# A change to a kernel

A Trainium2 kernel in raw Bass. Each change is traced through the code before it is run; then its result is given, and at the end why.

## The inputs

From the reference program:

~~~python
kernel_name = 'mk_gnn_resnorm_d2_gnn_r8_248d2e'
~~~

The reference program's inputs, by name, type and shape:

~~~text
x: float32 [6250, 256]
src: int32 [200000]
dst: int32 [200000]
edge_type_6: int32 [200000]
edge_type_64: int32 [200000]
L0_gnn_query_emb: float32 [256]
L0_gnn_Wq: float32 [256, 256]
L0_gnn_bq: float32 [256]
L0_gnn_Wk: float32 [256, 256]
L0_gnn_bk: float32 [256]
L0_gnn_Wv: float32 [256, 256]
L0_gnn_bv: float32 [256]
L0_gnn_rel_w: float32 [64, 64]
L0_gnn_Wo: float32 [256, 256]
L0_gnn_bo: float32 [256]
L0_gnn_gamma: float32 [256]
L0_gnn_beta: float32 [256]
L1_gnn_W: float32 [6, 256, 256]
L1_gnn_b: float32 [6, 256]
L1_gnn_in_proj_w: float32 [768, 256]
L1_gnn_in_proj_b: float32 [768]
L1_gnn_attn_out_w: float32 [256, 256]
L1_gnn_attn_out_b: float32 [256]
L1_gnn_proj_w: float32 [256, 256]
L1_gnn_proj_b: float32 [256]
~~~

## The kernel

This version passes the check below. Parts that the changes do not touch are left out, as marked.

~~~python
from contextlib import ExitStack
import concourse.bass as bass
from concourse import mybir
ALU = mybir.AluOpType
# ... lines 5 to 10 stand in the diff
P = 128
N = 6250
E = 200000
D = 256
H = 4
HD = D // H
R6 = 6
# ... lines 18 to 21 left out
BIG = float(2 ** 100)
EPS = 1e-5
NB = -(-N // P)
# ... lines 25 to 33 left out
WN = 21
WR = WN * R6
SBW = 12
# ... lines 37 to 39 left out
IW = 304
C1 = 128
CHUNKS4 = 25
# ... lines 43 to 48 stand in the diff
assert N == NU * UN and K1 >= E // C1 + NW
GB0, GB1 = -(-(NQ + 1) // P), -(-(NW + 1) // P)
class Scope:
# ... lines 52 to 56 left out
    def sb(self, name, shape, dt=F32):
        return self.ctx.enter_context(self.nc.sbuf_tensor(f"{self.tag}_{name}", shape, dt))
    def ps(self, name, shape, dt=F32):
        return self.ctx.enter_context(self.nc.psum_tensor(f"{self.tag}_{name}", shape, dt))
    def sem(self, name):
        if not self.give_back:
            return self.ctx.enter_context(self.nc.semaphore(f"{self.tag}_{name}"))
        self.sems.append(self.nc.alloc_semaphore(f"{self.tag}_{name}"))
        return self.sems[-1]
# ... lines 66 to 70 left out
        self.sem, self.n = sem, 0
# ... lines 72 to 75 left out
def past(i, n):
    return not isinstance(i, int) or i >= n
def prepare_phase(nc, a, t):
# ... lines 79 to 86 stand in the diff
        slot = s.sb("slot", [P, NW], I32)
        ubase = s.sb("ubase", [1, NU, 2], I32)
        seq = s.sb("seq", [P, GB1])
        part = s.sb("part", [P, GB1])
        part_i = s.sb("part_i", [P, GB1], I32)
        unit_i = s.sb("unit_i", [P, GB1], I32)
# ... lines 93 to 102 left out
        pad_i = s.sb("pad_i", [2, EPAD - E], I32)
        heads_i = s.sb("heads_i", [1, HEADS], I32)
# ... lines 105 to 107 left out
        pcol_i = s.sb("pcol_i", [P, 1], I32)
# ... lines 109 to 112 left out
        crow_i = s.sb("crow_i", [P, 2, GB1], I32)
        found_i = s.sb("found_i", [P, GB0 + GB1, 512], I32)
# ... lines 115 to 117 left out
        num_i = s.sb("num_i", [P, GB1 * P], I32)
        shr_i = s.sb("shr_i", [P, GB1 * P], I32)
# ... lines 120 to 125 left out
        step = s.sb("step", [P, G1])
        rng = [s.sb(f"rng{L}", [P, G1]) for L in range(2)]
        e0f = s.sb("e0f", [P, G1])
        e0i = [s.sb(f"e0i{L}", [P, G1], I32) for L in range(2)]
        rngneg = [s.sb(f"rngneg{L}", [P, G1]) for L in range(2)]
        rows_i = s.sb("rows_i", [P, G0, 4, P], I32)
# ... lines 132 to 137 left out
        chunk_f = s.sb("chunk_f", [P, G1])
        chunk_i = s.sb("chunk_i", [P, G1], I32)
        chunk_slot = s.sb("chunk_slot", [P, G1], U16)
# ... lines 141 to 145 left out
        uses = s.sb("uses", [P, G2], U16)
# ... lines 147 to 168 left out
        p_r = [s.ps(f"pr{i}", [P, 512]) for i in range(2)]
# ... lines 170 to 215 left out
        with nc.Block() as block:
            @block.vector
            def _(eng):
                v = nc.vector
                def link(ins):
                    eng.wait_ge(dve.sem, dve.up(ins))
                    return dve.n
# ... lines 223 to 245 left out
                def starts(L):
                    for g in range(GB[L]):
                        at = L * GB0 + g
                        eng.wait_ge(gathered[at], 16)
# ... lines 250 to 258 left out
                def visit_counts():
# ... lines 260 to 262 left out
                    link(v.tensor_scalar(shr_i[:, 0:NW], num_i[:, 0:NW], 7, None, ALU.logical_shift_right))
                    link(v.scalar_tensor_tensor(by_unit(off), by_unit(shr_i), float(C1), firsts(srow),
# ... lines 265 to 268 left out
                    link(v.tensor_tensor(by_unit(num_i), by_unit(junk), firsts(srow), ALU.subtract))
                    link(v.tensor_scalar(num_i[:, 0:NW], num_i[:, 0:NW], 7, None, ALU.logical_shift_right))
                    link(v.scalar_tensor_tensor(tiles[:, 0:NW], num_i[:, 0:NW], 1.0, tbeg[:, 0:NW],
                                                ALU.add, ALU.subtract))
                def chunk_ranges():
                    link(v.tensor_tensor(by_unit(srow), by_unit(sorted_start), firsts(sorted_start), ALU.subtract))
# ... lines 275 to 277 left out
                    link(v.tensor_tensor(ours_beg[:, :], ours_end[:, :], ours[:, :], ALU.subtract))
                def chunk_offsets():
                    link(v.scalar_tensor_tensor(off[:, 0:NW], srow[:, 0:NW], 1.0 / C1, tbeg[:, 0:NW],
                                                ALU.mult, ALU.subtract))
                    link(v.tensor_tensor(by_unit(off), by_unit(off),
                                         ours_beg[:, :].unsqueeze(2).to_broadcast([P, NU, SBW]), ALU.add))
                    link(v.tensor_tensor(doff[:, 0:NW - 1], off[:, 1:NW], off[:, 0:NW - 1], ALU.subtract))
                    link(v.tensor_tensor(srow[:, 0:NW], off[:, 0:NW], tbeg[:, 0:NW], ALU.add))
                def chunk_edges():
                    link(v.scalar_tensor_tensor(ours_edge[:, :], ours_beg[:, :], float(-C1),
                                                by_unit(sorted_start)[:, :, 0], ALU.mult, ALU.add))
                    link(v.tensor_tensor(ours_step[:, 0:NU - 1], ours_edge[:, 1:NU], ours_edge[:, 0:NU - 1],
                                         ALU.subtract))
                    link(v.tensor_scalar(past_f[:, :], step[:, 0:G2], 1.0, None, ALU.add))
                    link(v.memset(tiles[:, NW - 1:NW], float(2 * K1)))
                def places(g):
                    if g < G1:
                        link(v.scalar_tensor_tensor(junk[:, 0:NW - 1], tend[1][:, 0:NW - 1], step[:, g:g + 1],
                                                    doff[:, 0:NW - 1], ALU.is_le, ALU.mult,
                                                    accum_out=chunk_f[:, g:g + 1]))
                    if g < G2:
# ... lines 299 to 301 left out
                def first_of_rows():
                    link(v.scalar_tensor_tensor(edge_f[:, :], step[:, 0:G2], float(C1), edge_f[:, :],
                                                ALU.mult, ALU.add))
                    link(v.tensor_scalar(edge_f[:, :], edge_f[:, :], ours_edge[:, 0:1], float(E), ALU.add, ALU.min))
                    plan["edge"] = link(v.tensor_copy(edge_i[:, :], edge_f[:, :]))
                def last_uses(k):
                    link(v.tensor_scalar(junk[:, 0:NW], srow[:, 0:NW], past_f[:, k:k + 1], 0.0,
                                         ALU.subtract, ALU.min))
                    link(v.scalar_tensor_tensor(junk[:, 0:NW], tiles[:, 0:NW], -1.0, junk[:, 0:NW],
                                                ALU.mult, ALU.max, accum_out=uses_f[:, k:k + 1]))
                def chunk_lists():
# ... lines 313 to 321 stand in the diff
                    product()
                    link(v.tensor_copy(srow[:, 0:P * GB[L]], (p_b, p_rows)[L][:, 0:P * GB[L]]))
                    link(v.tensor_tensor(tiles[:, 0:nr], srow[:, 1:nr + 1], srow[:, 0:nr], ALU.subtract))
                    link(v.tensor_scalar(num_i[:, 0:nr], tiles[:, 0:nr], float(cs - 1), None, ALU.add))
                    link(v.tensor_scalar(shr_i[:, 0:nr], num_i[:, 0:nr], cs.bit_length() - 1, None,
                                         ALU.logical_shift_right))
                    link(v.tensor_scalar(tiles[:, 0:nr], shr_i[:, 0:nr], 1.0, None, ALU.max))
                def sort_units():
# ... lines 330 to 338 left out
                    for k, of in enumerate((off, tiles)):
# ... lines 340 to 343 left out
                    link(v.tensor_scalar(keycol[:, :], t.col[:, 0:1], float(UN), None, ALU.mult))
                    link(v.tensor_scalar(of_unit[:, 2, :], t.iota[0:NU, 0:SBW], float(WN), keycol[0:NU, 0:1],
                                         ALU.mult, ALU.add))
                    for k, to in enumerate((sorted_start, tiles, base)):
# ... lines 348 to 352 left out
                    link(v.memset(base[:, NW:NW + 1], float(-FAR)))
                    first = base[0:1, 0:NW].rearrange("p (u x) -> p u x", x=SBW)[:, :, 0]
                    for e in range(2):
                        link(v.tensor_scalar(ubase[:, :, e], first, float(e * SBW * WN // 2), None, ALU.add))
                def first_edges(L):
# ... lines 358 to 360 left out
                    link(v.tensor_tensor(tbeg[:, 0:nr], tend[L][:, 0:nr], tiles[:, 0:nr], ALU.subtract))
                    link(v.scalar_tensor_tensor(off[:, 0:nr], tbeg[:, 0:nr], float(-cs), begin[:, 0:nr],
                                                ALU.mult, ALU.add))
                    link(v.tensor_tensor(doff[:, 0:nr - 1], off[:, 1:nr], off[:, 0:nr - 1], ALU.subtract))
                    link(v.tensor_scalar(step[:, 0:gk], t.iota[:, 0:gk], float(P), t.col[:, 0:1], ALU.mult, ALU.add))
# ... lines 366 to 421 left out
                def make_rows(L, g):
                    rf = rows_f[g % 2]
                    of = rows_i[:, g % G0, :, :]
                    eng.wait_ge(rows_in[g % G0], 48 if L == 0 else 48 + 32 + (32 if g % G0 < G2 else 0) + 32 * (g // G0))
# ... lines 426 to 441 left out
                def take_rows(L, g):
                    product()
                    for dst, k in ((t.src0, 0),) if L == 0 else ((src1, 0), (row1, 1))[g >= G2:]:
                        link(v.tensor_copy(dst[:, P * g:P * g + P], p_rows[:, P * k:P * k + P]))
                    plan["taken", L, g] = dve.n
# ... lines 447 to 503 left out
            def _(eng):
                eng.iota(pcol_i[:, :], [[0, 1]], base=0, channel_multiplier=1).then_inc(iota_done, 2)
                eng.iota(t.iota_i[:, :], [[1, IW]], base=0, channel_multiplier=0).then_inc(iota_done, 2)
# ... lines 507 to 537 left out
                    eng.wait_ge(dve.sem, plan["read", 0, g])
# ... lines 539 to 545 left out
                    eng.wait_ge(dve.sem, plan["read", 1, g - G0])
# ... lines 547 to 556 left out
                eng.wait_ge(dve.sem, plan["taken", 1, G1 - 1])
# ... lines 558 to 562 left out
            def _(eng):
                STARTS, SPREAD, RANGES, ROWS = (8, 9), 21, (36, 67), (45, 76)
                def of_tables(n):
# ... lines 566 to 573 left out
                    for L in range(2):
                        at = n - RANGES[L]
                        if 0 <= at < len(batches(L)):
                            eng.wait_ge(dve.sem, plan["ranges", L, at])
                            if at:
                                eng.wait_ge(dve.sem, plan["range_taken", L, at - 1])
                            summed(at % 2, batches(L)[at][1])
                        at = n - ROWS[L]
                        if 0 <= at < GK[L]:
                            eng.wait_ge(dve.sem, plan["rows", L, at])
                            if at:
                                eng.wait_ge(dve.sem, plan["taken", L, at - 1])
# ... lines 586 to 588 left out
                def summed(d, many, to=p_b):
# ... lines 590 to 640 left out
            def _(eng):
# ... lines 642 to 661 left out
                def tile(i, par, first, rows):
# ... lines 663 to 677 left out
                    act(kv[par][:, :], p_kv[par][:, :], ACT.Copy).then_inc(kv_done, 1)
# ... lines 679 to 681 left out
                    act(rt[par][:, :, :].rearrange("p w c -> p (w c)"), p_r[par][0:R64, :],
                        ACT.Copy).then_inc(rt_done, 1)
                eng.wait_ge(rel_ps, 1)
                act(rel[:, :], p_r[0][:, 0:R64], ACT.Copy, scale=0.2).then_inc(rel_done, 1)
# ... lines 686 to 689 left out
            def _(eng):
# ... lines 691 to 703 left out
                def load(i, par, first, rows):
                    if not first:
                        eng.wait_ge(x_turned, i - 1)
                    eng.dma_start(x[par][0:rows, :], a["x"][bass.ds(i * P, rows), :]).then_inc(x_in[par], 16)
                    if past(i, 2):
                        store(i - 2, par)
                def store(i, par):
                    eng.wait_ge(kv_done, i + 1)
                    eng.sem_inc(t.sp_on, 1)
                    eng.dma_start(t.kv[bass.ds(i * P, P), :], kv[par][:, :]).then_inc(out_kv[par], 16)
# ... lines 714 to 738 left out
def attend_phase(nc, a, t):
    with ExitStack() as ctx:
        s = Scope(nc, ctx, "at", give_back=True)
        CH = 4
# ... lines 743 to 751 left out
        row = [s.sb(f"row{i}", [P, 2 * CH * C0], BF16) for i in range(4)]
        hot = [s.sb(f"hot{i}", [P, CH * C0]) for i in range(2)]
        col64 = s.sb("col64", [P, 1])
        half = s.sb("half", [P, 1])
# ... lines 756 to 806 left out
        with nc.Block() as block:
# ... lines 808 to 829 left out
            def _(eng):
# ... lines 831 to 843 left out
                def store(w, end, of):
# ... lines 845 to 847 left out
                    eng.dma_start(t.sums0[bass.ds(w * WQ, WQ), :].rearrange("n (h c) -> h n c", h=H),
                                  acc[:, bass.ds(of, 1), :].rearrange("p g c -> p (g c)")).then_inc(stored, 16)
# ... lines 850 to 895 left out
            def _(eng):
# ... lines 897 to 904 left out
                def scores(u, j):
# ... lines 906 to 909 left out
                    for c in range(CH):
                        o = CH * (j % 2) + c
                        at = slice(P * c, P * c + P)
# ... lines 913 to 948 left out
            def _(eng):
                act = nc.scalar.activation
                def load_rows(n, b):
                    if past(n, 4):
                        eng.wait_ge(hot_done, (n - 3) * 2)
                    at = bass.ds(n * 2 * CH * C0, 2 * CH * C0)
                    eng.dma_start(row[b][0:R64, :], t.rows0[1, at].partition_broadcast(R64)).then_inc(row_in[b], 16)
                    eng.dma_start(row[b][R64:P, :], t.rows0[0, at].partition_broadcast(P - R64)).then_inc(row_in[b], 16)
# ... lines 957 to 1013 left out
            def _(eng):
# ... lines 1015 to 1081 left out
                v.tensor_scalar(half[:, :], t.col[:, 0:1], float(R64), float(-R64), ALU.is_ge, ALU.mult).then_inc(setup, 1)
                eng.wait_ge(setup, 1)
                v.tensor_tensor(col64[:, :], half[:, :], t.col[:, 0:1], ALU.add).then_inc(setup, 1)
# ... lines 1085 to 1105 left out
def update_phase(nc, a, t):
    with ExitStack() as ctx:
        s = Scope(nc, ctx, "up")
        R = 3
        MASS, VALUES = 3 * VP - 1, (2 * VP - 1, VP + HD)
        wo, gamma, beta, bo, bv, wr, br = t.wo, t.gamma, t.beta, t.bo, t.bv, t.wr, t.br
# ... lines 1112 to 1129 left out
        y = [s.sb(f"y{i}", [P, D]) for i in range(R)]
        yg = s.sb("yg", [P, D])
        yb = s.sb("yb", [P, D])
# ... lines 1133 to 1139 stand in the diff
        p_x = s.ps("px", [P, 512])
        p_r = [s.ps(f"pr{i}", [P, 512]) for i in range(3)]
        w_in, x_in = t.uw_in, t.ux_in
# ... lines 1143 to 1149 left out
        y_done, x1_done = s.sem("y_done"), s.sem("x1_done")
        x1_out = [s.sem(f"x1_out{i}") for i in range(R)]
        xt_ps = s.sem("xt_ps")
# ... lines 1153 to 1160 stand in the diff
            with eng.Fori(3, NB // R) as k:
                for j in range(R):
                    body(k * R + j, j, k, P)
            body(NB - 1, 0, NB // R, N - (NB - 1) * P)
        assert NB % R == 1
        with nc.Block() as block:
# ... lines 1167 to 1176 stand in the diff
                    eng.dma_start(t.x1[bass.ds(i * P, P), :], x1[b][:, :]).then_inc(x1_out[b], 16)
                def tile(i, b, k, rows):
# ... lines 1179 to 1185 left out
                    if past(i, R):
                        eng.dma_start(x[b][0:rows, :], a["x"][bass.ds(i * P, rows), :]).then_inc(x_in[b], 16)
                    eng.dma_start(sums[b][:, 0:H * VP], t.sums0[bass.ds(i * P, P), :]).then_inc(x_in[b], 16)
                    if past(i, R):
                        eng.dma_start(vown[b][:, :].rearrange("p (b c) -> p b c", c=P),
                                      t.kv[bass.ds(i * P, P), :].rearrange("p (b c) -> p b c", c=P)[:, 0:4:3, :]
                                      ).then_inc(x_in[b], 16)
                        store(i - R, b)
                    if past(i, STORE):
                        store_rows(i - STORE, b)
                each(eng, tile)
                for i in range(NB - R, NB):
                    store(i, i % R)
                for j in range(NB - STORE, NB):
                    store_rows(j, j % R)
                for b in range(R):
                    eng.wait_ge(x1_out[b], 16 * ((NB + R - 1 - b) // R))
                    eng.wait_ge(tx_out[b], 16 * ((NB + R - 1 - b) // R))
            @block.gpsimd
            def _(eng):
                tt = nc.gpsimd.tensor_tensor
                def affine(i, b):
                    if past(i, 1):
                        eng.wait_ge(outer_step, i * 3 - 1)
                    eng.wait_ge(y_done, i * 2 + 2)
                    tt(yg[:, :], y[b][:, :], gamma[:, :], ALU.mult).then_inc(outer_step, 1)
# ... lines 1212 to 1214 left out
                    tt(yb[:, :], yg[:, :], beta[:, :], ALU.add).then_inc(outer_step, 1)
# ... lines 1216 to 1219 left out
                    tt(z2[b][:, :], yb[:, :], x[b][:, :], ALU.add).then_inc(outer_step, 1)
                def tile(i, b, k, rows):
                    eng.wait_ge(x_in[b], k * 48 + 48)
                    if past(i, R):
                        eng.wait_ge(z_done, i - R + 1)
# ... lines 1225 to 1233 stand in the diff
                    eng.wait_ge(msg_done, i + 1)
                    if past(i, R):
# ... lines 1236 to 1239 left out
                def tile(i, b, k, rows):
# ... lines 1241 to 1246 left out
                    if past(i, TURN):
                        turn_rows(i - TURN, b)
                    if past(i, TIMES):
                        for m in range(2):
                            relate_rows(i - TIMES, (b - TIMES) % R, m)
                    if not (isinstance(i, int) and i == NB - 1):
                        turn_message(i + 1, (b + 1) % R)
                    if past(i, TIMES):
                        relate_rows(i - TIMES, (b - TIMES) % R, 2)
# ... lines 1256 to 1262 left out
                def relate_rows(j, b, m):
                    if m == 0:
                        eng.wait_ge(xt_done, j + 1)
                    if past(j, 1):
                        eng.wait_ge(tx_done, j * 3 - 2 + m)
                    for k in range(2):
                        mm = eng.matmul(p_r[m][:, :], xt[b][:, k, :], wr[:, k, 512 * m:512 * m + 512],
# ... lines 1270 to 1274 left out
                for i in range(NB, NB + TIMES):
                    if i - TURN < NB:
                        turn_rows(i - TURN, (i - TURN) % R)
                    for m in range(3):
                        relate_rows(i - TIMES, (i - TIMES) % R, m)
            @block.scalar
            def _(eng):
# ... lines 1282 to 1285 left out
                def tile(i, b, k, rows):
# ... lines 1287 to 1293 left out
                    for h in range(2):
                        act(msg_t[b][:, h, :], p_t[b][:, P * h:P * h + P], ACT.Identity, bias=bv[:, h:h + 1]
# ... lines 1296 to 1301 stand in the diff
                        eng.wait_ge(tx_ps, (j - R) * 3 + 3)
                    act(xt[b][:, :, :].rearrange("p k n -> p (k n)"), p_x[:, 0:D], ACT.Copy).then_inc(xt_done, 1)
# ... lines 1304 to 1307 left out
                deviation(NB - 1, 0, var0, dev0)
                copy_rows(NB - 3, (NB - 3) % R)
# ... lines 1310 to 1315 stand in the diff
                def values(b):
                    whole = sums[b][:, :]
                    return bass.AP(tensor=whole.tensor, offset=whole.offset + 1,
# ... lines 1319 to 1344 left out
                def sum_rows(i, b):
                    eng.wait_ge(out_ps, i + 1)
                    eng.wait_ge(xb_done, i + 1)
                    if past(i, 1):
                        eng.wait_ge(y_done, i * 2)
# ... lines 1350 to 1361 left out
                def norm(i, m, out, of, dev_done, done):
# ... lines 1363 to 1365 left out
                    v.reciprocal(rdev[:, m:m + 1], dev[:, m:m + 1]).then_inc(done, 1)
                    yield
# ... lines 1368 to 1379 stand in the diff
                    if second:
                        moments(i - 2, 1, z2[b2], outer_step, i * 3 - 3)
                    next(row, None)
                    if first:
                        sum_rows(i - 1, b1)
                    next(row, None)
# ... lines 1386 to 1389 left out
                    next(row, None)
                    if first:
                        variance(i - 1, 0, y_done)
                    next(row, None)
# ... lines 1394 to 1398 left out
                    next(row, None)
                    if past(i - 1, R) and first:
                        eng.wait_ge(outer_step, (i - 1 - R) * 3 + 1)
                    mid = norm(i - 1, 0, y[b1], z, dev0, y_done) if first else iter(())
                    next(mid, None)
                    next(last, None)
# ... lines 1405 to 1411 stand in the diff
                    if rows < P:
                        eng.wait_ge(outer_step, (i - R) * 3 + 3)
# ... lines 1414 to 1418 left out
                each(eng, tile)
                stages(NB, NB % R, NB // R, False, True, True)
# ... lines 1421 to 1427 stand in the diff
        SN = SBW * WN
        SR = SBW * WR
        QP = 4 * WR
        HH = SN // 2
# ... lines 1432 to 1441 stand in the diff
        ends = s.sb("ends", [1, NW], U16)
        slot = s.sb("slot", [1, NW], I32)
# ... lines 1444 to 1451 stand in the diff
        out_b = s.sb("out_b", [P, 2])
        proj_b = s.sb("proj_b", [P, D])
# ... lines 1454 to 1463 left out
        x1 = s.sb("x1", [HH, 2, D])
        xb = s.sb("xb", [HH, 2, D])
# ... lines 1466 to 1473 left out
        shr = s.sb("shr", [P, WR])
        gt = [s.sb(f"gt{i}", [WR, GT]) for i in range(2)]
# ... lines 1476 to 1488 stand in the diff
        p_row = s.ps("prow", [P, 512])
        p_m = s.ps("pm", [P, 512])
# ... lines 1491 to 1494 left out
        x_in = [s.sem(f"x_in{i}") for i in range(XR // 4)]
        landed = s.sem("landed")
        hot = s.sem("hot")
        summed = s.sem("summed")
# ... lines 1499 to 1534 left out
        y_done = s.sem("y_done")
        y_out = s.sem("y_out")
# ... lines 1537 to 1565 left out
        with nc.Block() as block:
            @block.sync
            def _(eng):
# ... lines 1569 to 1583 left out
                eng.dma_start(uses[:, :], t.tables1[9][:, :]).then_inc(tables_in, 16)
                for j, of in enumerate((ends, slot, ubase)):
# ... lines 1586 to 1588 left out
                def store(w, end, of):
# ... lines 1590 to 1592 left out
                    eng.dma_start(t.agg[bass.ds(w * WR, WR), :], acc[:, bass.ds(of, 1), :].rearrange("p g c -> p (g c)")
                                  ).then_inc(stored, 16)
                def stores(n):
                    _, last = nc.values_load_multi_w_load_instructions(
                        ends[0:1, bass.ds(n * 6, 6)], engines=[mybir.EngineType.SP], min_val=1,
                        max_val=K1, skip_runtime_bounds_check_because=why)
                    _, of = nc.values_load_multi_w_load_instructions(
                        slot[0:1, bass.ds(n * 6, 6)], engines=[mybir.EngineType.SP], min_val=0,
                        max_val=AR - 1, skip_runtime_bounds_check_because=why)
# ... lines 1602 to 1608 left out
            def _(eng):
                eng.memset(one[:, :], 1.0).then_inc(made, 1)
                eng.wait_ge(made, 1)
                eng.affine_select(member0[:, :], one[:, :], [[-R6, WN]], ALU.is_ge, 0.0, base=0,
                                  channel_multiplier=1).then_inc(made, 1)
                eng.wait_ge(made, 2)
                eng.affine_select(member[:, :], member0[:, :], [[R6, WN]], ALU.is_ge, 0.0, base=R6 - 1,
# ... lines 1616 to 1618 left out
                def tell_landed(j):
                    eng.wait_ge(x_in[j % (XR // 4)], j // (XR // 4) * 64 + 64)
                    eng.sem_inc(landed, 4)
                for j in range(CHUNKS_OF_ROWS // 4):
                    n = j - XR // 4
                    if n == 0:
                        eng.wait_ge(tables_in, 16 * TABLES)
                    if n >= 0 and n % 2 == 0:
                        last_use = nc.values_load_multi_w_load_instructions(
                            uses[0:1, 4 * n:4 * n + 8], engines=[mybir.EngineType.Pool], min_val=1, max_val=K1,
                            skip_runtime_bounds_check_because=why)[1]
                    of = t.src_head if j < XR // 4 else src
                    for g in range(4 * j, 4 * j + 4):
                        if n >= 0:
# ... lines 1633 to 1639 stand in the diff
                        tell_landed(j - 1)
                tell_landed(CHUNKS_OF_ROWS // 4 - 1)
            @block.tensor
            def _(eng):
# ... lines 1644 to 1659 left out
                at = {}
                def places(k, todo):
                    if todo:
                        regs = nc.values_load_multi_w_load_instructions(
                            place[0:1, bass.ds(todo[0][0], len(todo))], engines=[mybir.EngineType.PE], min_val=0,
                            max_val=XR - 1, skip_runtime_bounds_check_because=why)[1]
                        for (c, q), reg in zip(todo, regs):
                            at[q] = reg
                def sums(k, c, q):
                    if q % 5 == 0:
                        eng.wait_ge(hot, k * (CHUNKS // 5) + q // 5 + 1)
# ... lines 1671 to 1679 stand in the diff
                    if c == 0:
                        eng.wait_ge(xt_done, i * 6 + 2 * piece + 2)
# ... lines 1682 to 1687 left out
                def scores(v, i, x):
# ... lines 1689 to 1695 left out
                    at = slice(WR * x, WR * x + WR)
                    for b in range(2):
                        for e in range(2):
                            rows = slice(HD * e, HD * e + HD)
                            mm = eng.matmul(p_sc[e][0:WR, WR * b:WR * b + WR], qk[rows, b, at],
                                            qk[rows, 2 + b, at], start=False, stop=(b == 1))
# ... lines 1702 to 1810 left out
            def _(eng):
# ... lines 1812 to 1827 left out
                def copy_rows(i, piece, k):
# ... lines 1829 to 1831 left out
                    act(xt[piece][:, k, :], p_row[:, 0:QP], ACT.Copy).then_inc(xt_done, 1)
                def copy_shares(v):
# ... lines 1834 to 1836 left out
                    act(shr[:, :], p_m[:, 0:WR], ACT.Copy).then_inc(shr_done, 1)
                def copy_gt(v, x):
# ... lines 1839 to 1841 left out
                    act(gt[x % 2][:, :].rearrange("p (h n) -> p h n", h=H),
                        p_m[0:WR, 0:P].rearrange("p (h n) -> p h n", h=H)[:, :, 0:WN], ACT.Copy).then_inc(gt_done, 1)
                def copy_u(v, i, x):
# ... lines 1845 to 1847 left out
                    act(ut[:, :, :, WN * x:WN * x + WN],
                        p_m[:, 0:2 * GT].rearrange("p (k h n) -> p k h n", k=2, h=H),
                        ACT.Copy).then_inc(u_done, 1)
                def deviations(i):
                    eng.wait_ge(aggr, i * 2 + 2)
                    act(dev[:, :], mv[:, :, 1], ACT.Sqrt, bias=eps[0:HH, 0:1]).then_inc(dev_done, 1)
# ... lines 1854 to 1875 left out
                def store(i):
                    first = first_nodes(i)
                    eng.wait_ge(y_done, i + 1)
                    for half in range(2):
                        rows = (HH, UN - HH)[half]
                        eng.dma_start(out[bass.ds(first[half], rows), :], y[0:rows, half, :]).then_inc(y_out, 16)
                def take_keeps(k, lo, hi):
# ... lines 1883 to 1897 left out
                    for n in range(lo, hi):
                        o = 5 * n % AR
                        act(kp[:, o:o + 5], keep[:, bass.ds(k * CHUNKS + n * 5, 5)], ACT.Copy).then_inc(kept, 1)
# ... lines 1901 to 1948 left out
                eng.wait_ge(y_out, 32 * NU)
            @block.vector
            def _(eng):
                v_ = nc.vector
                def set_head(n):
                    at = slice(25 * n, 25 * n + 25)
                    v_.tensor_copy(rw[:, at], t.row_head[:, at]).then_inc(rw_set, 1)
# ... lines 1956 to 1967 left out
                def add_sum(k, c, q):
                    eng.wait_ge(summed, c + 1)
# ... lines 1970 to 1973 left out
                    v_.scalar_tensor_tensor(acc[:, q % AR, :], acc[:, (q - 1) % AR, :], kp[0:WR, q % AR:q % AR + 1],
                                            p_a[q % BANKS][0:WR, 0:D], ALU.mult, ALU.add).then_inc(acc_done, 1)
# ... lines 1976 to 2007 left out
                def add_bias(i):
# ... lines 2009 to 2011 left out
                    v_.tensor_tensor(xb[:, :, :], x1[:, :, :], proj_b[0:HH, :].unsqueeze(1).to_broadcast([HH, 2, D]),
                                     ALU.add).then_inc(xb_done, 1)
                def take(i, k):
                    eng.wait_ge(g_ps, i * 3 + k + 1)
                    if k < 2:
                        for j in range(2):
                            of, bias = ((att, qkv_b[:, 4 + j:5 + j]), (hid, out_b[:, j:j + 1]))[k]
                            ins = v_.tensor_scalar(of[:, j, :], p_n[:, SN * j:SN * j + SN], bias, None, ALU.add)
# ... lines 2020 to 2026 stand in the diff
                def moments(i):
                    eng.wait_ge(g_done, i * 3 + 3)
                    if past(i, 1):
                        eng.wait_ge(aggr, i * 2)
                    for half in range(2):
                        v_.bn_stats(stats[:, half, :], z[:, half, :]).then_inc(stat, 1)
                    for half in range(2):
                        eng.wait_ge(stat, i * 2 + 1 + half)
                        if half == 0 and past(i, 1):
                            eng.wait_ge(y_done, i)
                        eng.sem_inc(t.dve_on, 1)
                        v_.bn_aggr(mv[:, half, :], stats[:, half, :]).then_inc(aggr, 1)
                def norm(i):
# ... lines 2040 to 2047 stand in the diff
                    ins.then_inc(y_done, 1)
                def turn(k, r, i, x):
# ... lines 2050 to 2070 left out
                v_.memset(acc[:, AR - 1, :], 0.0).then_inc(acc_zero, 1)
# ... lines 2072 to 2077 left out
                v_.tensor_scalar(member6[:, :], member[:, :], 1.0 / R6, None, ALU.mult)
# ... lines 2079 to 2098 left out
def resnorm_gnn(nc, a, out):
    with ExitStack() as ctx:
        s = Scope(nc, ctx, "g")
        t = Tensors()
        t.pads = {n: nc.dram_tensor(f"pad_{n}", [EPAD], I32, kind="Internal").ap()
                  for n in ("src", "dst", "edge_type_6", "edge_type_64")}
        t.kv = nc.dram_tensor("kv_rows", [NB * P, KV], F32, kind="Internal").ap()
        t.rows0 = nc.dram_tensor("rows0", [2, G0 * P * C0], BF16, kind="Internal").ap()
        t.sums0 = nc.dram_tensor("sums0", [NQ * WQ, H * VP], F32, kind="Internal").ap()
# ... lines 2108 to 2130 stand in the diff
            t.rneed0 = s0.sb("rneed0", [1, G0 * P], U16)
            t.rslot0 = s0.sb("rslot0", [1, G0 * P], I32)
            t.ends0 = s0.sb("ends0", [1, NQ], U16)
            t.slot0 = s0.sb("slot0", [1, NQ], I32)
            prepare_phase(nc, a, t)
            t.wo = s0.sb("wo", [P, 2, D])
            t.gamma, t.beta, t.bo = (s0.sb(n, [P, D]) for n in ("gamma", "beta", "bo"))
            t.bv = s0.sb("bv", [P, 2])
            t.wr = s0.sb("wr", [P, 2, R6 * D])
            t.br = s0.sb("br", [P, R6 * D])
            t.ux = [s0.sb(f"ux{i}", [P, D]) for i in range(3)]
            t.uvown = [s0.sb(f"uvown{i}", [P, D]) for i in range(3)]
# ... lines 2143 to 2151 left out
def kernel(**inputs):
# ... lines 2153 to 2158 left out
    for name in _INS:
        arr = _np.ascontiguousarray(inputs[name])
        arrays[f"in_{name}_dram"] = arr
        aps[name] = nc.dram_tensor(f"in_{name}_dram", arr.shape, _mybir.dt.from_np(arr.dtype),
                                   kind="ExternalInput").ap()
    out = nc.dram_tensor("out_0_dram", (N, D), _mybir.dt.float32, kind="ExternalOutput").ap()
# ... lines 2165 to 2167 left out
~~~

## The check

Each version is built for the chip and then run in the instruction-level simulator with its race detector on. The run must end, and the outputs must be finite and agree with the reference within bounds. A version can fail by a data race, a semaphore race, a deadlock, NaN or inf, wrong values, a read of memory that it has not written, or a refusal by the build. The simulator fills memory that was never written with NaN and refuses most reads of bytes that still belong to an earlier tile.

## Change 1, to the kernel above

~~~diff
--- before.py
+++ after.py
@@ -5,6 +5,7 @@
 ACT = mybir.ActivationFunctionType
 AXX = mybir.AxisListType.X
 F32 = mybir.dt.float32
+F32R = mybir.dt.float32r
 BF16 = mybir.dt.bfloat16
 I32 = mybir.dt.int32
 U16 = mybir.dt.uint16
@@ -43,6 +44,7 @@
 CHUNKS = SBW * CHUNKS4 // 4
 K1 = NU * CHUNKS
 RING1 = 25
+ROWS_RING = 24
 ACCS = 8
 CHUNKS_OF_ROWS = -(-(E // C1 + NU + 1) // 32) * 32
 G0, G1, G2 = -(-K0 // P), -(-(K1 + 24) // P), -(-CHUNKS_OF_ROWS // P)
@@ -79,8 +81,8 @@
     with ExitStack() as ctx:
         s = Scope(nc, ctx, "pre", give_back=True)
         src1 = s.sb("src1", [P, G2 * P], I32)
-        row1 = s.sb("row1", [P, G1 * P])
-        keep = s.sb("keep", [P, G1 * P])
+        row1 = s.sb("row1", [P, G1 * P], BF16)
+        keep = s.sb("keep", [P, G1 * P], BF16)
         need = s.sb("need", [P, G1 * P], U16)
         ends = s.sb("ends", [P, NW], U16)
         before = s.sb("before", [P, NW], I32)
@@ -313,9 +315,10 @@
                     link(v.tensor_scalar(uses[:, :], uses_f[:, :], -1.0, float(K1), ALU.mult, ALU.min))
                     link(v.tensor_tensor(chunk_f[:, :], chunk_f[:, :], step[:, 0:G1], ALU.add))
                     link(v.tensor_scalar(chunk_f[:, :], chunk_f[:, :], float(CHUNKS_OF_ROWS - 1), None, ALU.min))
-                    link(v.tensor_copy(chunk_i[:, :], chunk_f[:, :]))
-                    link(v.tensor_scalar(chunk_i[:, :], chunk_i[:, :], 31, None, ALU.bitwise_and))
-                    link(v.tensor_copy(chunk_slot[:, :], chunk_i[:, :]))
+                    link(v.tensor_scalar(chunk_i[:, :], chunk_f[:, :], 2731.0, None, ALU.mult))
+                    link(v.tensor_scalar(chunk_i[:, :], chunk_i[:, :], 16, None, ALU.logical_shift_right))
+                    link(v.scalar_tensor_tensor(chunk_slot[:, :], chunk_i[:, :], float(-ROWS_RING), chunk_f[:, :],
+                                                ALU.mult, ALU.add))
                     plan["chunk_lists"] = link(v.tensor_scalar(chunk_landed[:, :], chunk_f[:, :], 1.0, None, ALU.add))
                 def tile_counts(L):
                     nr, cs = NR[L], CS[L]
@@ -1133,7 +1136,8 @@
         z2 = [s.sb(f"z2{i}", [P, D]) for i in range(R)]
         x1 = [s.sb(f"x1{i}", [P, D]) for i in range(R)]
         xt = [s.sb(f"xt{i}", [P, 2, P]) for i in range(R)]
-        tx = [s.sb(f"tx{i}", [P, R6 * D]) for i in range(R)]
+        tx = [s.sb(f"tx{i}", [P, R6, D]) for i in range(R)]
+        halves = [s.sb(f"halves{i}", [P, R6, 2, D]) for i in range(R)]
         p_to = [s.ps(f"pto{i}", [P, 512]) for i in range(R)]
         p_t = [p[:, 0:D] for p in p_to]
         p_o = [p[:, D:2 * D] for p in p_to]
@@ -1153,8 +1157,10 @@
         xt_done = s.sem("xt_done")
         tx_ps = s.sem("tx_ps")
         tx_done = s.sem("tx_done")
+        high_done = s.sem("high_done")
+        low_done = s.sem("low_done")
         tx_out = [s.sem(f"tx_out{i}") for i in range(R)]
-        TURN, TIMES, TAKE, STORE = 3, 4, 5, 6
+        TURN, TIMES, TAKE, SPLIT, STORE = 3, 4, 5, 6, 7
         def each(eng, body):
             for j in range(3 * R):
                 body(j, j % R, j // R, P)
@@ -1167,10 +1173,10 @@
             @block.sync
             def _(eng):
                 def store_rows(j, b):
-                    eng.wait_ge(tx_done, j * 3 + 3)
+                    eng.wait_ge(low_done, j * 3 + 3)
                     eng.sem_inc(t.sp_on, 1)
                     eng.dma_start(t.tx[bass.ds(j * (P * R6), P * R6), :].rearrange("(p r) o -> p (r o)", r=R6),
-                                  tx[b][:, :]).then_inc(tx_out[b], 16)
+                                  halves[b][:, :, :, :].rearrange("p r k o -> p (r k o)")).then_inc(tx_out[b], 16)
                 def store(i, b):
                     eng.wait_ge(x1_done, i * 2 + 2)
                     eng.sem_inc(t.sp_on, 1)
@@ -1225,9 +1231,18 @@
                     tt(xb[b][:, :], x[b][:, :], bo[:, :], ALU.add).then_inc(xb_done, 1)
                     if past(i, 1):
                         affine(i - 1, (b - 1) % R)
+                    if past(i, SPLIT):
+                        low_halves(i - SPLIT, (b - SPLIT) % R)
+                def low_halves(j, b):
+                    for m in range(3):
+                        eng.wait_ge(high_done, j * 3 + m + 1)
+                        tt(halves[b][:, 2 * m:2 * m + 2, 1, :], tx[b][:, 2 * m:2 * m + 2, :],
+                           halves[b][:, 2 * m:2 * m + 2, 0, :], ALU.subtract).then_inc(low_done, 1)
                 eng.wait_ge(w_in, 16 * 8)
                 each(eng, tile)
                 affine(NB - 1, (NB - 1) % R)
+                for j in range(NB - SPLIT, NB):
+                    low_halves(j, j % R)
             @block.tensor
             def _(eng):
                 def turn_message(i, b):
@@ -1296,6 +1311,15 @@
                             ).then_inc(msg_t_done, 1)
                     if past(i, TURN):
                         copy_rows(i - TURN, b)
+                    if past(i, SPLIT):
+                        high_halves(i - SPLIT, (b - SPLIT) % R, k + (b - SPLIT) // R)
+                def high_halves(j, b, uses):
+                    for m in range(3):
+                        eng.wait_ge(tx_done, j * 3 + m + 1)
+                        if m == 0 and past(j, R):
+                            eng.wait_ge(tx_out[b], uses * 16)
+                        act(halves[b][:, 2 * m:2 * m + 2, 0, :].bitcast(F32R), tx[b][:, 2 * m:2 * m + 2, :],
+                            ACT.Copy).then_inc(high_done, 1)
                 def copy_rows(j, b):
                     eng.wait_ge(xt_ps, j + 1)
                     if past(j, R):
@@ -1310,6 +1334,8 @@
                 deviation(NB - 1, 1, var1, dev1)
                 copy_rows(NB - 2, (NB - 2) % R)
                 copy_rows(NB - 1, (NB - 1) % R)
+                for j in range(NB - SPLIT, NB):
+                    high_halves(j, j % R, j // R)
             @block.vector
             def _(eng):
                 v = nc.vector
@@ -1368,12 +1394,12 @@
                     eng.wait_ge(done, i * 2 + 1)
                     v.tensor_scalar(out[:, :], of[:, :], mv[:, m, 0:1], rdev[:, m:m + 1], ALU.subtract,
                                     ALU.mult).then_inc(done, 1)
-                def take_rows(j, b, uses, m):
+                def take_rows(j, b, m):
                     eng.wait_ge(tx_ps, j * 3 + m + 1)
-                    if m == 0 and past(j, R):
-                        eng.wait_ge(tx_out[b], uses * 16)
-                    v.tensor_tensor(tx[b][:, 512 * m:512 * m + 512], p_r[m][:, :], br[:, 512 * m:512 * m + 512],
-                                    ALU.add).then_inc(tx_done, 1)
+                    if past(j, R):
+                        eng.wait_ge(low_done, (j - R) * 3 + m + 1)
+                    v.tensor_tensor(tx[b][:, 2 * m:2 * m + 2, :].rearrange("p r o -> p (r o)"), p_r[m][:, :],
+                                    br[:, 512 * m:512 * m + 512], ALU.add).then_inc(tx_done, 1)
                 def stages(i, b, k, mean, first, second):
                     b1, b2 = (b - 1) % R, (b - 2) % R
                     row = mean_row(i, b, k) if mean else iter(())
@@ -1405,7 +1431,7 @@
                     next(mid, None)
                     if past(i, TAKE):
                         for m in range(3):
-                            take_rows(i - TAKE, (b - TAKE) % R, k + (b - TAKE) // R, m)
+                            take_rows(i - TAKE, (b - TAKE) % R, m)
                 def slot_uses(i, k, b):
                     return k if b == 2 else k - 1
                 def tile(i, b, k, rows):
@@ -1421,7 +1447,7 @@
                 stages(NB + 1, (NB + 1) % R, (NB + 1) // R, False, False, True)
                 for j in range(NB + 2 - TAKE, NB):
                     for m in range(3):
-                        take_rows(j, j % R, j // R, m)
+                        take_rows(j, j % R, m)
 def relate_mix_phase(nc, a, out, t):
     with ExitStack() as ctx:
         s = Scope(nc, ctx, "rm")
@@ -1432,10 +1458,10 @@
         GT = H * WN
         AHEAD, WEIGH, GATHER, NODE = 4, 2, 3, 3
         LEAD = SBW + 8
-        BANKS, XR, OR, AR, IR = 3, 32, 15, 25, 75
+        BANKS, XR, OR, AR, IR = 3, ROWS_RING, 15, 25, 75
         src = s.sb("src", [P, G2 * P], I32)
-        row = s.sb("row", [P, G1 * P])
-        keep = s.sb("keep", [P, G1 * P])
+        row = s.sb("row", [P, G1 * P], BF16)
+        keep = s.sb("keep", [P, G1 * P], BF16)
         need = s.sb("need", [1, G1 * P // 5, 2], U16)
         place = s.sb("place", [1, G1 * P], U16)
         uses = s.sb("uses", [1, G2 * P], U16)
@@ -1444,8 +1470,8 @@
         ubase = s.sb("ubase", [1, 2 * NU], I32)
         rw = s.sb("rw", [P, IR])
         kp = s.sb("kp", [P, AR])
-        xg = s.sb("xg", [P, XR, D])
-        oh = s.sb("oh", [P, OR, WR])
+        xg = s.sb("xg", [P, XR, 2, D])
+        oh = s.sb("oh", [P, OR, WR], F32R)
         acc = s.sb("acc", [WR, AR, D])
         wt = s.sb("wt", [P, 2, 10, P])
         qkv_b = s.sb("qkv_b", [P, 6])
@@ -1476,13 +1502,13 @@
         srow = s.sb("srow", [WR, SBW, D])
         ut = s.sb("ut", [P, 2, H, SN])
         att = s.sb("att", [P, 2, SN])
-        hid = s.sb("hid", [P, 2, SN])
+        hid = att
         z = s.sb("z", [HH, 2, D])
         stats = s.sb("stats", [HH, 2, 6])
         mv = s.sb("mv", [HH, 2, 2])
         dev = s.sb("dev", [HH, 2])
         rdev = s.sb("rdev", [HH, 2])
-        y = s.sb("y", [HH, 2, D])
+        y = z
         p_a = [s.ps(f"pa{i}", [P, 512]) for i in range(BANKS)]
         p_sc = [s.ps(f"psc{e}", [P, 512]) for e in range(2)]
         p_q = s.ps("pq", [P, 512])
@@ -1633,7 +1659,7 @@
                             eng.wait_ge(summed, last_use[g % 8])
                             eng.sem_inc(t.pool_on, 1)
                         eng.indirect_dma_start(
-                            out=xg[:, g % XR, :], out_offset=None, in_=t.tx,
+                            out=xg[:, g % XR, :, :].rearrange("p k c -> p (k c)"), out_offset=None, in_=t.tx,
                             in_offset=bass.IndirectOffsetOnAxis(ap=of[:, g:g + 1], axis=0),
                         ).then_inc(x_in[j % (XR // 4)], 16)
                     if j:
@@ -1671,9 +1697,11 @@
                         eng.wait_ge(kept, k * (CHUNKS // 5) + q // 5 + 1)
                     if past(c, BANKS):
                         eng.wait_ge(acc_done, c - BANKS + 1)
-                    eng.matmul(p_a[q % BANKS][0:WR, 0:D], oh[:, q % OR, :],
-                               xg[:, bass.ds(at[q], 1), :].rearrange("p g c -> p (g c)"), start=True, stop=True
-                               ).then_inc(summed, 1)
+                    for half in (1, 0):
+                        mm = eng.matmul(p_a[q % BANKS][0:WR, 0:D], oh[:, q % OR, :],
+                                        xg[:, bass.ds(at[q], 1), half, :].rearrange("p g c -> p (g c)").bitcast(F32R),
+                                        start=(half == 1), stop=(half == 0))
+                    mm.then_inc(summed, 1)
                 def queries_keys(i, j):
                     c, piece = j % 4, j // 4
                     n = i * 12 + j
@@ -2020,7 +2048,7 @@
                     else:
                         eng.wait_ge(xb_done, i + 1)
                         if past(i, 1):
-                            eng.wait_ge(y_done, i)
+                            eng.wait_ge(y_out, i * 32)
                         ins = v_.tensor_tensor(z[:, :, :].rearrange("p h c -> p (h c)"), p_n[0:HH, 0:2 * D],
                                                xb[:, :, :].rearrange("p h c -> p (h c)"), ALU.add)
                     ins.then_inc(g_done, 1)
@@ -2040,8 +2068,6 @@
                     eng.wait_ge(dev_done, i + 1)
                     v_.reciprocal(rdev[:, :], dev[:, :]).then_inc(rdev_done, 1)
                     eng.wait_ge(rdev_done, i + 1)
-                    if past(i, 1):
-                        eng.wait_ge(y_out, i * 32)
                     for half in range(2):
                         ins = v_.tensor_scalar(y[:, half, :], z[:, half, :], mv[:, half, 0:1], rdev[:, half:half + 1],
                                                ALU.subtract, ALU.mult)
@@ -2108,23 +2134,23 @@
         t.q0 = nc.dram_tensor("q0", [NQ * P, P], F32, kind="Internal").ap()
         t.r0 = nc.dram_tensor("r0", [NQ * R64, P], F32, kind="Internal").ap()
         t.tables1 = [nc.dram_tensor(f"tables1_{k}", [P if k < 3 else 1, width], dt, kind="Internal").ap()
-                     for k, (dt, width) in enumerate(((I32, G2 * P), (F32, G1 * P), (F32, G1 * P), (U16, G1 * P),
+                     for k, (dt, width) in enumerate(((I32, G2 * P), (BF16, G1 * P), (BF16, G1 * P), (U16, G1 * P),
                                                       (U16, NW), (I32, NW), (I32, 2 * NU),
                                                       (U16, G1 * P), (U16, G1 * P), (U16, G2 * P)))]
         t.x1 = nc.dram_tensor("x1_rows", [NB * P, D], F32, kind="Internal").ap()
-        t.tx = nc.dram_tensor("tx_rows", [NB * P * R6, D], F32, kind="Internal").ap()
+        t.tx = nc.dram_tensor("tx_rows", [NB * P * R6, 2 * D], F32, kind="Internal").ap()
         t.agg = nc.dram_tensor("agg_rows", [NW * WR, D], F32, kind="Internal").ap()
-        t.iota_i = s.sb("iota_i", [P, IW], I32)
         t.iota = s.sb("iota", [P, IW])
         t.col = s.sb("col", [P, 1])
         t.ident = s.sb("ident", [P, P])
         t.ident_b = s.sb("ident_b", [P, P], BF16)
-        t.ones = s.sb("ones", [P, P])
         t.src_head = s.sb("src_head", [P, 50], I32)
         t.row_head = s.sb("row_head", [P, 50])
         t.pool_on, t.pe_on, t.dve_on, t.sp_on = (s.sem(n) for n in ("pool_on", "pe_on", "dve_on", "sp_on"))
         with ExitStack() as layer0:
             s0 = Scope(nc, layer0, "g0")
+            t.iota_i = s0.sb("iota_i", [P, IW], I32)
+            t.ones = s0.sb("ones", [P, P])
             t.src0 = s0.sb("src0", [P, G0 * P], I32)
             t.fresh0 = s0.sb("fresh0", [P, 2 * G0 * P])
             t.need0 = s0.sb("need0", [1, G0 * P], U16)
~~~

### Trace

1. Hunks in order.
 - Names F32R and ROWS_RING = 24 are added.
 - prepare: `row1`, `keep` become BF16; `chunk_slot` becomes chunk mod 24.
 - update: `tx` takes shape [P,6,D]; new `halves[3]` [P,6,2,D]; semaphores `high_done`, `low_done`; SPLIT = 6, STORE 6 to 7.
 - SP `store_rows` waits `low_done` and stores `halves[b]`.
 - GpSimd gets `low_halves`, ScalarE gets `high_halves`, VectorE `take_rows` waits `low_done`.
 - relate_mix: XR = 24, `xg` [P,24,2,D], `oh` F32R, two matmuls per visit, `hid = att`, `y = z`, moved `y_out` wait.
 - DRAM `tx` rows double to 2*D; `iota_i` and `ones` move into the layer0 scope.

2. Chunk slot arithmetic. `chunk_f` is capped at CHUNKS_OF_ROWS - 1. E // C1 is 1562, so the cap is near 1600, and 1600 * 2731 is about 4.4 million, below 2^24 and exact in fp32. c * 2731 / 65536 exceeds c / 24 by c * 8 / 1572864, which stays under 1/24 for c < 8192, so the shift yields the floor. For c = 47: 128357 >> 16 = 1, and 47 - 24 = 23, inside `max_val=XR - 1`.

3. Ring in the gather. XR // 4 = 6, so there are six `x_in` semaphores. At j = 6, n = 0: `uses[0:8]` is loaded, g = 24..27, g % 8 = 0..3, the last uses of chunks 0..3. At j = 7, n = 1: g % 8 = 4..7, chunks 4..7. The reload falls on even j, where 4j % 8 = 0. `tell_landed` waits j // 6 * 64 + 64, and the group six earlier was already awaited. `t.src_head` needs 24 of its 50 columns. Landing of chunk g needs issues up to at most g + 7, so uses of g - 17; the margin stands for chunks that rise by one per visit. The padding visits lie in lines left out.

4. VectorE, ScalarE and GpSimd in update. For tile j:
 - `take_rows` writes `tx[b]` after `low_done >= (j - 3) * 3 + m + 1`. That GpSimd read itself waits `high_done`, so both earlier readers of the slot have finished.
 - `high_halves` waits `tx_done >= j*3+m+1`, then writes `halves[b][..., 0, :]`.
 - `low_halves` waits `high_done >= j*3+m+1`, then writes the other half.
 Since (b - 6) % 3 = b, SPLIT calls name slot j % 3, and `uses` = k - 2 = j // 3. The shapes are [P,2,D] on all sides. Neither operand of GpSimd is PSUM.

5. SP store in the same pipeline. STORE is now 7, and the caller, unchanged, is `if past(i, STORE): store_rows(i - STORE, b)`. Is b still the slot of tile i - STORE? `each` calls body(i, i % 3, ...). Under STORE = 6, (i - 6) % 3 = i % 3. Under 7, the slot of i - 7 is (b - 1) % 3, while b itself is passed.

6. By hand. At i = 7, b = 1: `store_rows(0, 1)` waits `low_done >= 3`, which covers tile 0 in `halves[0]`, then reads `halves[1]` and writes DRAM rows of tile 0. At i = 8, b = 2: `store_rows(1, 2)` waits `low_done >= 6` and reads `halves[2]`, tile 2's slot. At i = 9, b = 0: `store_rows(2, 0)` waits `low_done >= 9` and reads `halves[0]`, tile 3's slot. In the middle, i = 25, b = 1: tile 18 lives in slot 0, slot 1 is read. The tail `store_rows(j, j % R)` for j = 42..48 is right.

7. Is that read ordered against slot 1's writers? `high_halves(1, 1)` waits `tx_done >= 4` and, because past(1, 3) is false, no `tx_out`. `low_halves(1, 1)` waits only `high_done` 4..6. The store waits only `low_done >= 3`, with no wait for values 4..6. Neither side waits for the other, so the DMA read and the ScalarE and GpSimd writes of `halves[1]` are unordered. The Trainium skill's overview says that engines have separate instruction streams and meet only through semaphores. This holds on any schedule.

8. Does a hang precede it? Stores per slot: loop i = 7..48 gives 14 each, the tail adds 3, 2, 2, so 17, 16, 16, equal to the final `tx_out` waits. `high_halves(3, 0)` needs `tx_out[0] >= 16`, supplied at i = 9 by a store needing only tile 2. No deadlock follows. The wrong rows would also carry the wrong tile's bytes, or bytes not yet written by this phase, which shows later.

9. Later places.
 - DRAM rows: "(p r) o -> p (r o)" over 2*D gives 3072 columns, equal to `halves` flattened.
 - The low matmul starts the group and the high one stops it in one bank; only the last increments `summed`. On PE, matmuls complete in program order, by the tensor engine page.
 - `y = z`: the next write of z waits `y_out >= i * 32`, closing the DMA read of the previous unit.
 - `hid = att`: its readers stand in lines left out.
 - relate_mix space: `xg` adds 16384 bytes; the tables give back 7680, `hid` and `y` about 4064, `iota_i` and `ones` 1728; the total cannot be formed.

10. Weighing. The slot error of steps 5 to 7 is certain and lies in the first `store_rows` call of the update loop, before any output exists. Stale or unwritten bytes and wrong values come from the same line, but the unordered read of `halves[1]` against its writers is the direct fault under the race detector. The forecast is a data race, with a read of unwritten bytes as the nearest alternative.

Verdict before the run: it fails with a data race (chance of passing: 3 in 100).

### Result

The version read memory that it had not written, or went out of bounds.

~~~text
RuntimeError: Attempt to read data for sbuf tensor up_halves1 (id: 210) accessed memory that's potentially conflicting with
  - at_rec (line 60, 
~~~

## Trying a fix

Steps 5 and 6 found this: at i = 7 `store_rows(0, 1)` reads `up_halves1`, not yet written, whose bytes still belong to `at_rec` of the attend phase. Line 60 is the allocation in `sb`; the message is cut there. The repair must pass the slot of tile i - STORE.

~~~diff
--- before.py
+++ after.py
@@ -1199,5 +1199,5 @@
                         store(i - R, b)
                     if past(i, STORE):
-                        store_rows(i - STORE, b)
+                        store_rows(i - STORE, (b - STORE) % R)
                 each(eng, tile)
                 for i in range(NB - R, NB):
~~~

At i = 7 slot (1 - 7) % 3 = 0 is read, which `low_done >= 3` covers, and slot 1 waits until i = 8. Stores per slot stay 17, 16, 16, and `high_halves(j)` then waits for the store of tile j - 3, with no cycle found. Allocations are unchanged. What remains is a second fault in the relate_mix phase, such as the ring of 24 chunks or the moved `y_out` wait, whose partners are partly left out. Chance of passing: 82 in 100.

The patched version passed the check.

The run confirms the cause: with the slot index corrected, the whole check passes; the patched version was not run on a chip. This cures the fault, because the awaited count now covers the slot read. It adds no order and gives up no part of the change. The try's "not yet written" is stronger than the message. Steps 5 and 6 found only the wrong slot; that bytes of it still belong to `at_rec` comes from the message. No other printed call shows the slip.

## Why change 1 failed

The deciding rule is the stated check's own: the simulator refuses most reads of bytes that still belong to an earlier tile. The same call stands in the passing kernel. There STORE is 6, a multiple of R = 3, so `b` was the slot of tile i - STORE as well.

By the code a chip would be harmed (not run): the DMA would put another slot's bytes in tile 0's rows of `t.tx`, which the indirect gather later reads.

The trace in hindsight. Steps 5 to 7 reached the real lines and the right slot, and their numbers recount correctly. Step 8's store counts of 17, 16 and 16 also hold. The error is in ranking. Step 8 puts the "bytes not yet written by this phase" later, and step 10 calls the unordered access "the direct fault under the race detector".

Both assume, unchecked, that the race is reported before the read itself is refused. Step 6 already had the event: a store whose wait covers tile 0 alone, reading a slot that nothing obliges to be full. The missing order is real, but the refusal comes at the read. The patched version shows that one wrong index lay behind both.

To carry over. When a pipeline lag changes, recompute every slot passed with it: a lag that is no multiple of the ring size needs `(b - lag) % R`. If the first wrong-slot read can come before that slot's first write, rank the refused read ahead of the race.
